# Ordering of the row-centering writes into the shared gate buffer in the MLP front end (ACT against PE and the vector engine)

A Trainium2 kernel in raw Bass, reviewed for correctness before it was run.

## The reference

~~~python
import numpy as np
import jax
import jax.numpy as jnp
def _softmax(x, axis=-1):
    return jax.nn.softmax(x, axis=axis)
def _gelu(x):
    return jax.nn.gelu(x, approximate=True)
def _silu(x):
    return jax.nn.silu(x)
def _sigmoid(x):
    return jax.nn.sigmoid(x)
def _layernorm(x, axis=-1, eps=1e-05):
    m = jnp.mean(x, axis=axis, keepdims=True)
    v = jnp.var(x, axis=axis, keepdims=True)
    return (x - m) / jnp.sqrt(v + eps)
def _scatter_add(tgt, idx, src, axis=0):
    return tgt.at[idx].add(src)
def _segment_sum(src, seg, n):
    return jax.ops.segment_sum(src, seg, n)
kernel_name = 'mk_flamingo_gated_d1_seqx_r4_45ef9e'
def setup_inputs(seed: int=0):
    np.random.seed(seed)
    _w = jnp.asarray
    def _rec_inputs():
        import jax
        import jax.numpy as jnp
        _rk = jax.random.key(seed)
        x = 2.818e-05 + 1 * jax.random.normal(jax.random.fold_in(_rk, 1), (4, 512, 512), jnp.float32)
        _lenS = 512 - jax.random.randint(jax.random.fold_in(_rk, 7), (4,), 0, max(1, 512 // 4) + 1, jnp.int32)
        _lenS2 = 512 - jax.random.randint(jax.random.fold_in(_rk, 8), (4,), 0, max(1, 512 // 4) + 1, jnp.int32)
        _ctx_1024P = jax.random.normal(jax.random.fold_in(_rk, 11), (4, 16, 256), jnp.float32)
        _ctx_1024c = jax.random.dirichlet(jax.random.fold_in(_rk, 511), 0.3 * jnp.ones((16,), jnp.float32), (4, 512))
        _ctx_1024t = jnp.einsum('bsk,bkd->bsd', _ctx_1024c, _ctx_1024P)
        _ctx_1024t = _ctx_1024t * jax.lax.rsqrt(jnp.mean(jnp.square(_ctx_1024t)) + 1e-12) * 0.953939
        ctx_1024 = 7.22013e-05 + 1.00017 * (_ctx_1024t + 0.3 * jax.random.normal(jax.random.fold_in(_rk, 611), (4, 512, 256), jnp.float32))
        _g = jax.random.normal(jax.random.fold_in(_rk, 9001), (2, 1), jnp.float32)
        _g = jnp.sign(_g) * jnp.maximum(jnp.abs(_g), 1.0) + (_g == 0) * 1.0
        g_xattn = _g[0]
        g_ffn = _g[1]
        return (x, ctx_1024, g_xattn, g_ffn)
    x, ctx_1024, g_xattn, g_ffn = _rec_inputs()
    def _L0_xattn_setup():
        import jax, jax.numpy as jnp
        import numpy as np
        B_, L_, D_MODEL = (4, 512, 256)
        D_STATE, D_CONV, EXPAND = (16, 4, 2)
        D_INNER = EXPAND * D_MODEL
        DT_RANK = (D_MODEL + 15) // 16
        def silu(x):
            return x * jax.nn.sigmoid(x)
        key = jax.random.key(seed)
        ks = jax.random.split(key, 10)
        f32 = jnp.float32
        hidden_states = jax.random.normal(ks[0], (B_, L_, D_MODEL), dtype=f32)
        z = jax.random.normal(ks[1], (B_, D_INNER, L_), dtype=f32)
        in_proj_w = jax.random.normal(ks[2], (D_INNER, D_MODEL), dtype=f32) * 0.02
        conv_w = jax.random.normal(ks[3], (D_INNER, 1, D_CONV), dtype=f32) * 0.1
        conv_b = jax.random.normal(ks[4], (D_INNER,), dtype=f32) * 0.02
        x_proj_w = jax.random.normal(ks[5], (DT_RANK + 2 * D_STATE, D_INNER), dtype=f32) * 0.02
        dt_proj_w = jax.random.uniform(ks[6], (D_INNER, DT_RANK), dtype=f32, minval=-DT_RANK ** (-0.5), maxval=DT_RANK ** (-0.5))
        dt = jnp.exp(jax.random.uniform(ks[7], (D_INNER,), dtype=f32, minval=np.log(0.001), maxval=np.log(0.1)))
        dt_proj_b = jnp.log(jnp.expm1(dt))
        A_log = jnp.log(jnp.broadcast_to(jnp.arange(1, D_STATE + 1, dtype=f32), (D_INNER, D_STATE)))
        D = jnp.ones((D_INNER,), f32)
        return {'hidden_states': hidden_states, 'z': z, 'in_proj_w': in_proj_w, 'conv_w': conv_w, 'conv_b': conv_b, 'x_proj_w': x_proj_w, 'dt_proj_w': dt_proj_w, 'dt_proj_b': dt_proj_b, 'A_log': A_log, 'D': D}
    _L0_xattn_all = _L0_xattn_setup()
    _L0_xattn_in = {k: v for k, v in _L0_xattn_all.items() if k in ('in_proj_w', 'conv_w', 'conv_b', 'x_proj_w', 'dt_proj_w', 'dt_proj_b', 'A_log', 'D')}
    del _L0_xattn_all
    def _L0_ffn_setup():
        import jax, jax.numpy as jnp
        import numpy as np
        N_EMBD = 512
        D_FF = 4 * N_EMBD
        BATCH, SEQ = (4, 512)
        EPS = 1e-05
        def rmsnorm(x):
            return x * jax.lax.rsqrt(jnp.mean(x * x, axis=-1, keepdims=True) + 1e-06)
        def activation_quant(x):
            scale = 127.0 / jnp.clip(jnp.max(jnp.abs(x), axis=-1, keepdims=True), EPS, None)
            return jnp.clip(jnp.round(x * scale), -128, 127) / scale
        def weight_quant(w):
            scale = 1.0 / jnp.clip(jnp.mean(jnp.abs(w)), EPS, None)
            return jnp.clip(jnp.round(w * scale), -1, 1) / scale
        def bitlinear(x, w):
            xn = rmsnorm(x)
            xq = xn + jax.lax.stop_gradient(activation_quant(xn) - xn)
            wq = w + jax.lax.stop_gradient(weight_quant(w) - w)
            return jnp.einsum('bsi,oi->bso', xq, wq)
        key = jax.random.key(seed)
        k0, k1, k2, k3 = jax.random.split(key, 4)
        x = jax.random.normal(k0, (BATCH, SEQ, N_EMBD), dtype=jnp.float32)
        s_in = 1.0 / np.sqrt(N_EMBD)
        s_ff = 1.0 / np.sqrt(D_FF)
        w1 = jax.random.normal(k1, (D_FF, N_EMBD), dtype=jnp.float32) * s_in
        w2 = jax.random.normal(k2, (D_FF, N_EMBD), dtype=jnp.float32) * s_in
        w3 = jax.random.normal(k3, (N_EMBD, D_FF), dtype=jnp.float32) * s_ff
        return {'x': x, 'w1': w1, 'w2': w2, 'w3': w3}
    _L0_ffn_all = _L0_ffn_setup()
    _L0_ffn_in = {k: v for k, v in _L0_ffn_all.items() if k in ('w1', 'w2', 'w3')}
    del _L0_ffn_all
    return {'x': x, 'ctx_1024': ctx_1024, 'g_xattn': g_xattn, 'g_ffn': g_ffn, 'L0_xattn_in_proj_w': _L0_xattn_in['in_proj_w'], 'L0_xattn_conv_w': _L0_xattn_in['conv_w'], 'L0_xattn_conv_b': _L0_xattn_in['conv_b'], 'L0_xattn_x_proj_w': _L0_xattn_in['x_proj_w'], 'L0_xattn_dt_proj_w': _L0_xattn_in['dt_proj_w'], 'L0_xattn_dt_proj_b': _L0_xattn_in['dt_proj_b'], 'L0_xattn_A_log': _L0_xattn_in['A_log'], 'L0_xattn_D': _L0_xattn_in['D'], 'L0_ffn_w1': _L0_ffn_in['w1'], 'L0_ffn_w2': _L0_ffn_in['w2'], 'L0_ffn_w3': _L0_ffn_in['w3']}
def reference(x, ctx_1024, g_xattn, g_ffn, L0_xattn_in_proj_w, L0_xattn_conv_w, L0_xattn_conv_b, L0_xattn_x_proj_w, L0_xattn_dt_proj_w, L0_xattn_dt_proj_b, L0_xattn_A_log, L0_xattn_D, L0_ffn_w1, L0_ffn_w2, L0_ffn_w3):
    import jax
    import jax.numpy as jnp
    def _L0_xattn_ref(hidden_states, z, in_proj_w, conv_w, conv_b, x_proj_w, dt_proj_w, dt_proj_b, A_log, D):
        import jax, jax.numpy as jnp
        import numpy as np
        B_, L_, D_MODEL = (4, 512, 256)
        D_STATE, D_CONV, EXPAND = (16, 4, 2)
        D_INNER = EXPAND * D_MODEL
        DT_RANK = (D_MODEL + 15) // 16
        def silu(x):
            return x * jax.nn.sigmoid(x)
        Bsz, L, _ = hidden_states.shape
        d_inner, _, d_conv = conv_w.shape
        dt_rank = dt_proj_w.shape[1]
        d_state = A_log.shape[1]
        x = jnp.einsum('bld,ed->bel', hidden_states, in_proj_w)
        xc = jax.lax.conv_general_dilated(x, conv_w, window_strides=(1,), padding=[(d_conv - 1, 0)], feature_group_count=d_inner, dimension_numbers=('NCH', 'OIH', 'NCH'))
        x = silu(xc + conv_b[None, :, None])
        x_dbl = jnp.einsum('bdl,ed->bel', x, x_proj_w)
        dt_low, Bm, Cm = jnp.split(x_dbl, [dt_rank, dt_rank + d_state], axis=1)
        dt = jnp.einsum('brl,dr->bdl', dt_low, dt_proj_w)
        dt = jax.nn.softplus(dt + dt_proj_b[None, :, None])
        A = -jnp.exp(A_log)
        dt_t = jnp.moveaxis(dt, -1, 0)
        B_t = jnp.moveaxis(Bm, -1, 0)
        C_t = jnp.moveaxis(Cm, -1, 0)
        u_t = jnp.moveaxis(x, -1, 0)
        def step(state, inp):
            d, b, c, u = inp
            dA = jnp.exp(d[..., None] * A)
            state = state * dA + (d * u)[..., None] * b[:, None, :]
            y = jnp.einsum('bdn,bn->bd', state, c)
            return (state, y)
        state0 = jnp.zeros((Bsz, d_inner, d_state), x.dtype)
        _, ys = jax.lax.scan(step, state0, (dt_t, B_t, C_t, u_t))
        y = jnp.moveaxis(ys, 0, 2)
        y = y + D[None, :, None] * x
        y = y * silu(z)
        return jnp.swapaxes(y, 1, 2)
    def _L0_ffn_ref(x, w1, w2, w3):
        import jax, jax.numpy as jnp
        import numpy as np
        N_EMBD = 512
        D_FF = 4 * N_EMBD
        BATCH, SEQ = (4, 512)
        EPS = 1e-05
        def rmsnorm(x):
            return x * jax.lax.rsqrt(jnp.mean(x * x, axis=-1, keepdims=True) + 1e-06)
        def activation_quant(x):
            scale = 127.0 / jnp.clip(jnp.max(jnp.abs(x), axis=-1, keepdims=True), EPS, None)
            return jnp.clip(jnp.round(x * scale), -128, 127) / scale
        def weight_quant(w):
            scale = 1.0 / jnp.clip(jnp.mean(jnp.abs(w)), EPS, None)
            return jnp.clip(jnp.round(w * scale), -1, 1) / scale
        def bitlinear(x, w):
            xn = rmsnorm(x)
            xq = xn + jax.lax.stop_gradient(activation_quant(xn) - xn)
            wq = w + jax.lax.stop_gradient(weight_quant(w) - w)
            return jnp.einsum('bsi,oi->bso', xq, wq)
        h = jax.nn.silu(bitlinear(x, w1)) * bitlinear(x, w2)
        return bitlinear(h, w3)
    x = x + jnp.tanh(g_xattn[0]) * _L0_xattn_ref(ctx_1024, _layernorm(x, axis=-1), L0_xattn_in_proj_w, L0_xattn_conv_w, L0_xattn_conv_b, L0_xattn_x_proj_w, L0_xattn_dt_proj_w, L0_xattn_dt_proj_b, L0_xattn_A_log, L0_xattn_D)
    x = x + jnp.tanh(g_ffn[0]) * _L0_ffn_ref(_layernorm(x, axis=-1), L0_ffn_w1, L0_ffn_w2, L0_ffn_w3)
    return x
_drawn_inputs = setup_inputs
def setup_inputs(seed=0):
    import zlib
    import numpy as np
    out = dict(_drawn_inputs(seed))
    spreads = {'L0_xattn_D': (1.0, 0.6)}
    factors = {'L0_xattn_conv_b': 3.946,
     'L0_xattn_x_proj_w': 8.0,
     'L0_xattn_dt_proj_w': 8.0,
     'L0_xattn_dt_proj_b': 8.0,
     'L0_xattn_A_log': 8.0}
    for name, (base, spread) in spreads.items():
        noise = np.random.default_rng([zlib.crc32(name.encode()), seed]).standard_normal(out[name].shape)
        drawn = base * np.exp(spread * noise) if base else spread * noise
        out[name] = jnp.asarray(drawn.astype(out[name].dtype))
    for name, factor in factors.items():
        out[name] = (out[name] * factor).astype(out[name].dtype)
    return out
~~~

## The kernel before

This version failed with a data race:

~~~text
RaceCondition: Single-core race (core 0)
WRITE(gbuf) without proper synchronization with prior op READ(gbuf) which is PE instruction #1254, but this WRITE is only synchronized with PE instructions through #1253.
Prior Instruction I-4177 :  PE Matmult out=[dt.float32@da0_set:[[1024, 128], [1, 128]]] in=[dt.float32@ident_set:[[128, 128], [1, 128]], dt.float32@gbuf_set+128:[[2048, 128], [1, 128]]] start_tensor_calc=True stop_tensor_calc=True is_transpose=True tile_size=(128, 128) tile_position=(0, 0) 
Current Instruction I-2245 : ACT Activation wait:S[s_mlp_scalar]>=203 out=[dt.float32@gbuf_set:[[2048, 128], [1, 512]]] in=[dt.float32@room_set:[[6912, 128], [1, 512]], dt.float32@sm_set+198:[[256, 128], [1, 1]], 1, 0] func=ActivationFunctionType.Identity  update:S[s_mlp_scalar]++1
~~~

Parts that the change does not touch are left out, as marked.

~~~python
from contextlib import ExitStack
import concourse.bass as bass
from concourse import mybir
from concourse.alu_op_type import AluOpType as ALU
ACT = mybir.ActivationFunctionType
AX = mybir.AxisListType
F32 = mybir.dt.float32
BF16 = mybir.dt.bfloat16
U8 = mybir.dt.uint8
P = 128
NB, L, DM = 4, 512, 512
DC = 256
NS, RANK = 16, 16
NE = DM // P
KC = DC // P
FF = 2048
KF = FF // P
NCH = FF // 512
TAPS = 4
WCOLS = DM * FF // P
GN = 2
STEPS = NS // GN
PER = NE * STEPS
ALL = NB * PER
NH = 6
LEAD = 4
MAGIC = 12582912.0
FRONT = {1: 1, 2: 9, 3: 17}
ROWS = RANK + 2 * NS
WC = 2048
NW = 3 * WCOLS // WC
# ... lines 32 to 34 left out
LAST = tile_slot(NB * NE - 1) + 10
# ... lines 36 to 48 left out
def build(nc, book, x, ctx_t, in_w, xp_w, dt_w, weights, consts, out):
    u_dram = nc.dram_tensor("u_scratch", [NB, P, NE, L], F32).ap()
    dt_dram = nc.dram_tensor("dt_scratch", [NB, P, NE, L], F32).ap()
    du_dram = nc.dram_tensor("du_scratch", [NB, P, NE, L], F32).ap()
    bc_dram = nc.dram_tensor("bc_scratch", [NB, 2 * NS, L], F32).ap()
    with ExitStack() as ctx:
        def sb(name, shape, dt=F32):
            return ctx.enter_context(nc.sbuf_tensor(name, shape, dt))
        def sem(name):
            return ctx.enter_context(nc.semaphore(name))
# ... lines 59 to 74 left out
        dbank = [ctx.enter_context(nc.psum_tensor(f"da{i}", [P, GN, L], F32)) for i in range(2)]
        bank_y, bank_a, bank_b, bank_t = [ctx.enter_context(nc.psum_tensor(f"bank_{n}", [P, 512], F32))
# ... lines 77 to 136 left out
        PV, PA, PG = line("prep_vector"), line("prep_scalar"), line("prep_pool")
        FV, FA, FP = line("front_vector"), line("front_scalar"), line("front_tensor")
        GV, GA, GP = line("softplus_vector"), line("softplus_scalar"), line("dt_proj_tensor")
        ZV, ZA, ZG = line("z_vector"), line("z_scalar"), line("z_pool")
        WV, WA, WP = line("weight_vector"), line("weight_scalar"), line("weight_tensor")
        YV, YP = line("turn_vector"), line("turn_tensor")
        MV, MA, MP, MG = line("mlp_vector"), line("mlp_scalar"), line("mlp_tensor"), line("mlp_pool")
# ... lines 144 to 304 left out
            v.wait_ge(*ZV.now())
            ZV.did(v.tensor_scalar(zbias_h, zbias, 0.5, None, ALU.mult), "scales")
        def z_slot(i):
            b, q = i // NE, i % NE
            return 7 + STEPS * q if b == 0 else PER * b + 6 + 6 * q
        def z_scalar(act, i):
            b, q = i // NE, i % NE
            if i == 0:
                act.wait_ge(*ZV.of("scales"))
            if q == 0 and b:
                act.wait_ge(*d_x.of(b))
            if b:
                act.wait_ge(*MP.of(("xT", i - NE)))
                if i > NE:
                    act.wait_ge(*MV.of(("g", i - NE - 1, NCH - 1)))
            elif i < NE - 1:
                act.wait_ge(*FV.of(("u", q + 1, NE - 1)))
            else:
                act.wait_ge(*ZV.of(("zz", i - 1)))
            act.activation(gbuf[:, q, :], xin[:, q, :], ACT.Identity, bias=zbias[:, i:i + 1], scale=rstd[:, i:i + 1])
            ZA.did(act.activation((bank_a if b else bank_b)[:, :], xin[:, q, :], ACT.Tanh,
                                  bias=zbias_h[:, i:i + 1], scale=rstd_h[:, i:i + 1]), ("z", i))
        def z_vector(v, i):
            b, q = i // NE, i % NE
            v.wait_ge(*ZA.of(("z", i)))
            ZV.did(v.scalar_tensor_tensor(out=gbuf[:, q, :], in0=(bank_a if b else bank_b)[:, :], scalar=1.0,
                                          in1=gbuf[:, q, :], op0=ALU.add, op1=ALU.mult), ("zz", i))
        def gate(v, g):
            v.wait_ge(s_sum, STEPS * (g + 1))
            v.wait_ge(*ZV.of(("zz", g)))
            v.tensor_tensor(gbuf[:, g % NE, :], bank_y[:, :], gbuf[:, g % NE, :], ALU.mult).then_inc(s_gate, 1)
        def sum_slot(i):
            return 6 + 3 * i // 2
        def sum_stage(i):
            return (1, 2, 0)[i % 3]
        def round_slot(i):
            return 26 + i if i < 8 else (36, 37, 38, 41)[i - 8]
        def sign_slot(i):
            return round_slot(i) + 1
        def round_stage(i):
            return (0, 3, 4, 5, 6, 0, 3, 4, 0, 3, 4, 0)[i]
        def place_before(i):
            return (None, None, None, None, None, 0, 1, 2, 5, 6, 7, 8)[i]
        def weight_sum(act, i):
            s = stage[sum_stage(i)]
            act.wait_ge(*d_stage[sum_stage(i)].of(("sum", i)))
            WA.did(act.activation(s, s, ACT.Abs, accum_out=wsum[:, i:i + 1]), ("sum", i))
        def weight_sum_vector(v, i):
            v.wait_ge(*d_stage[sum_stage(i)].of(("sum", i)))
            WV.did(v.tensor_reduce(wsum[:, i:i + 1], stage[sum_stage(i)], AX.X, ALU.add, apply_absolute_value=True),
                   ("sum", i))
        def weight_total(pe):
            pe.wait_ge(*WA.of(("sum", NW - 2)))
            pe.wait_ge(*WV.of(("sum", NW - 1)))
            pe.wait_ge(*GV.of(("du", NB - 1, NE - 1)))
            WP.did(pe.matmul(bank_t[:, 0:NW], ones[:, :], wsum, start=True, stop=True), "total")
        def weight_mean(v):
            v.wait_ge(*WP.of("total"))
            WV.did(v.reduce_sum(wtot, bank_t[:, 0:NW].rearrange("p (a b) -> p a b", a=3), AX.X), "mean")
            v.wait_ge(*WV.now())
            WV.did(v.tensor_scalar(wmean, wtot, 1.0 / (DM * FF), 1e-5, ALU.mult, ALU.max))
            v.wait_ge(*WV.now())
            WV.did(v.reciprocal(winv, wmean))
            v.wait_ge(*PA.of("gates"))
            WV.did(v.tensor_scalar(gx_h, gates[:, 0:1], 0.5, None, ALU.mult))
            WV.did(v.tensor_scalar(m1h, wmean[:, 0:1], 0.5 / 127.0, None, ALU.mult))
            WV.did(v.tensor_scalar(m1, wmean[:, 0:1], 1.0 / 127.0, None, ALU.mult))
            WV.did(v.tensor_scalar(m2, wmean[:, 1:2], 1.0 / 127.0, None, ALU.mult))
            WV.did(v.tensor_scalar(m12h, wmean[:, 0:1], wmean[:, 1:2], 0.5 / (127.0 * 127.0), ALU.mult, ALU.mult))
            WV.did(v.scalar_tensor_tensor(out=g3d, in0=wmean[:, 2:3], scalar=1.0 / 127.0, in1=gates[:, 1:2],
                                          op0=ALU.mult, op1=ALU.mult))
            v.wait_ge(*WV.now())
        def weight_round(v, i):
            s = stage[round_stage(i)]
            v.wait_ge(*d_stage[round_stage(i)].of(("round", i)))
            WV.did(v.tensor_scalar(s, s, winv[:, i // 4:i // 4 + 1], MAGIC, ALU.mult, ALU.add), ("round", i))
        def weight_sign(act, i):
            act.wait_ge(*WV.of(("round", i)))
            if i == 0:
                act.wait_ge(*d_dtw.of(("dtw", NB - 1)))
                act.wait_ge(*d_duw.of(("duw", NB - 1)))
                act.wait_ge(*d_uw.of(("uw", NB - 1)))
                act.wait_ge(*d_bw.of(("bw", NB - 1)))
            c = i % 4
            WA.did(act.activation(wq[:, i // 4, c * WC:(c + 1) * WC], stage[round_stage(i)], ACT.Sign, bias=nmagic),
                   ("sign", i))
        def times_b(g_, k):
            b, q, s = where(k)
            g = k // STEPS
            if k >= NH:
                g_.wait_ge(s_sum, k - NH + 1)
            if s == 0:
                if g < 2:
                    g_.wait_ge(*GV.of(("du", 0, g)))
                else:
                    g_.wait_ge(*d_q[g % 2].of(g))
            if q == 0:
                g_.wait_ge(*d_bb[s].of(b))
            g_.tensor_tensor(hh[k % NH][:, :, :], du2[:, g % 2, :].unsqueeze(1).to_broadcast([P, GN, L]),
                             bb[:, s * GN:(s + 1) * GN, :], ALU.mult).then_inc(s_m1, 1)
        def exp(act, k):
            b, q, s = where(k)
            g = k // STEPS
            if k >= 2:
                act.wait_ge(s_scan, k - 1)
            else:
                act.wait_ge(*PV.of("zeros"))
            if k == 0:
                act.wait_ge(*PV.of("a_neg"))
            if s == 0:
                if g < 2:
                    act.wait_ge(*GA.of(("dt", 0, g)))
                else:
                    act.wait_ge(*d_q[g % 2].of(g))
            for j in range(GN):
                ins = act.activation(dbank[k % 2][:, j, 1:L], dt2[:, g % 2, 1:L], ACT.Exp,
                                     scale=a_neg[:, q, s * GN + j:s * GN + j + 1])
            ins.then_inc(s_exp, 1)
        def scan(v, k):
            v.wait_ge(s_m1, k + 1)
            v.wait_ge(s_exp, k + 1)
            h = hh[k % NH][:, :, :].rearrange("p a b -> p (a b)")
            v.tensor_tensor_scan(h, dbank[k % 2][:, :, :].rearrange("p a b -> p (a b)"), h, 0.0,
                                 ALU.mult, ALU.add).then_inc(s_scan, 1)
        def times_c(g_, k):
            b, q, s = where(k)
            g_.wait_ge(s_scan, k + 1)
            if q == 0:
                g_.wait_ge(*d_cc[s].of(b))
            g_.tensor_tensor(hh[k % NH][:, :, :], hh[k % NH][:, :, :], cc[:, s * GN:(s + 1) * GN, :],
                             ALU.mult).then_inc(s_m2, 1)
        def sums(pe, k):
            b, q, s = where(k)
            g = k // STEPS
            if s == 0:
                if g:
                    pe.wait_ge(s_gate, g)
                else:
                    pe.wait_ge(*PV.of("diag_d"))
                if g < 2:
                    pe.wait_ge(*FA.of(("u", 0, g)))
                else:
                    pe.wait_ge(*d_q[g % 2].of(g))
                pe.matmul(bank_y[:, :], diag_d[:, q, :], u2[:, g % 2, :], start=True, stop=False).then_inc(s_seed, 1)
            pe.wait_ge(s_m2, k + 1)
            for j in range(GN):
                mm = pe.matmul(bank_y[:, :], ident[:, :], hh[k % NH][:, j, :], start=False,
                               stop=(s == STEPS - 1 and j == GN - 1))
            mm.then_inc(s_sum, 1)
        def turn_bank(b, t):
            return bank_t if b < NB - 1 else (bank_t, dbank[0][:, 0, :], dbank[0][:, 1, :], dbank[1][:, 0, :])[t]
        def turn_tensor(pe, b, t):
            if t == 0:
                pe.wait_ge(s_gate, NE * (b + 1))
                if b:
                    pe.wait_ge(*MV.of(("out", NE * b - 1)))
                else:
                    pe.wait_ge(*WV.of("mean"))
            elif b < NB - 1:
                pe.wait_ge(*YV.of(("x", b, t - 1)))
            for d in range(NE):
                mm = pe.transpose(turn_bank(b, t)[:, d * P:(d + 1) * P], gbuf[:, d, t * P:(t + 1) * P], ident[:, :])
            YP.did(mm, ("t", b, t))
        def turn_vector(v, b, t):
            v.wait_ge(*YP.of(("t", b, t)))
            if b:
                v.wait_ge(*d_out[t].of(NE * (b - 1) + t))
            YV.did(v.scalar_tensor_tensor(out=x2[:, t, :], in0=turn_bank(b, t)[:, :], scalar=gx_h,
                                          in1=xin[:, t, :], op0=ALU.mult, op1=ALU.add), ("x", b, t))
        w1q = wq[:, 0, :].rearrange("p (k n) -> p k n", k=NE)
        w2q = wq[:, 1, :].rearrange("p (k n) -> p k n", k=NE)
        w3q = wq[:, 2, :].rearrange("p (k n) -> p k n", k=KF)
        def at_end(i):
            return i // NE == NB - 1
        def bank_ab(i, c):
            return (dbank[0][:, 0, :], dbank[0][:, 1, :]) if at_end(i) and c % 2 else (bank_a, bank_b)
        def bank_x(i):
            return bank_y if at_end(i) else bank_t
        def bank_h(i, g):
            return dbank[1][:, 0, :] if at_end(i) and g % 2 else bank_t
        def bank_g(i):
            return dbank[1][:, 1, :] if at_end(i) else bank_t
        def h_at(i):
            return hbuf_end if at_end(i) and i % 2 else hbuf
        def stats_vector(v, i):
            t = i % NE
            v.wait_ge(*YV.of(("x", i // NE, t)))
            MV.did(v.bn_stats(st6[:, t, :], x2[:, t, :]), ("st", i))
        def aggr_vector(v, i):
            t = i % NE
            v.wait_ge(*MV.of(("st", i)))
            MV.did(v.bn_aggr(mv[:, t, :], st6[:, t, :]), ("mv", i))
        def center_scalar(act, i, n):
            t = i % NE
            act.wait_ge(*MV.of(("mv", i + n - 1)))
            if i == 0:
                act.wait_ge(*PV.of("consts"))
            MA.did(act.activation(v1[:, t:t + n], mv[:, t:t + n, 1], ACT.Identity, bias=tiny, scale=1.0 + 1e-6),
                   ("v1", i))
            MA.did(act.activation(nm[:, t:t + n], mv[:, t:t + n, 0], ACT.Copy, scale=-1.0))
            act.wait_ge(*MA.now())
            for j in range(n):
                ins = act.activation(gbuf[:, t + j, :], x2[:, t + j, :], ACT.Identity, bias=nm[:, t + j:t + j + 1])
            MA.did(ins, ("xc", i))
        def cfac_pool(g_, i, n):
            t = i % NE
            g_.wait_ge(*MA.of(("v1", i)))
            MG.did(g_.tensor_tensor(cfac[:, t:t + n], v1[:, t:t + n], nhalf[:, 0:n], ALU.pow), ("cfac", i))
        def rows_vector(v, i, n):
            t = i % NE
            v.wait_ge(*MA.of(("xc", i)))
            MV.did(v.tensor_reduce(am[:, t:t + n], gbuf[:, t:t + n, :], AX.X, ALU.max, apply_absolute_value=True))
            v.wait_ge(*MG.of(("cfac", i)))
            v.wait_ge(*MV.now())
            for j in range(t, t + n):
                c = slice(j, j + 1)
                MV.did(v.tensor_scalar(amx[:, c], am[:, c], cfac[:, c], 1e-5, ALU.mult, ALU.max))
            v.wait_ge(*MV.now())
            MV.did(v.reciprocal(ri[:, t:t + n], amx[:, t:t + n]))
            for j in range(t, t + n):
                c = slice(j, j + 1)
                MV.did(v.tensor_scalar(sah[:, c], amx[:, c], m1 if at_end(i) else m1h, None, ALU.mult), ("sah", i + j - t))
            v.wait_ge(*MV.now())
            for j in range(t, t + n):
                c = slice(j, j + 1)
                MV.did(v.tensor_scalar(cs[:, c], ri[:, c], cfac[:, c], 127.0, ALU.mult, ALU.mult), ("cs", i + j - t))
            for j in range(t, t + n):
                c = slice(j, j + 1)
                if at_end(i):
                    MV.did(v.tensor_scalar(kk[:, c], amx[:, c], m2, None, ALU.mult))
                else:
                    MV.did(v.tensor_scalar(kk[:, c], amx[:, c], amx[:, c], m12h, ALU.mult, ALU.mult))
            v.wait_ge(*MV.now())
            for j in range(t, t + n):
                c = slice(j, j + 1)
                MV.did(v.tensor_scalar(k2[:, c], kk[:, c], kk[:, c], 1.0 / FF, ALU.mult, ALU.mult), ("k2", i + j - t))
        def xr_scalar(act, i):
            b, t = i // NE, i % NE
            act.wait_ge(*MV.of(("cs", i)))
            if i:
                act.wait_ge(*MP.of(("xT", i - 1)))
            MA.did(act.activation(xr, gbuf[:, t, :], ACT.Identity, bias=magic, scale=cs[:, t:t + 1]), ("xr", i))
        def xt_tensor(pe, i):
            pe.wait_ge(*MA.of(("xr", i)))
            if not at_end(i) and i % NE >= 2:
                pe.wait_ge(*MV.of(("out", i - 2)))
            elif i % NE:
                pe.wait_ge(*MA.of(("xqT", i - 1)))
            else:
                pe.wait_ge(*YV.of(("x", i // NE, NE - 1)))
            for k in range(NE):
                mm = pe.transpose(bank_x(i)[:, k * P:(k + 1) * P], xr[:, k * P:(k + 1) * P], ident[:, :])
            MP.did(mm, ("xT", i))
        def xqt_scalar(act, i):
            act.wait_ge(*MP.of(("xT", i)))
            if i >= 2:
                act.wait_ge(*MP.of(("b", i - 2, NCH - 1)))
            MA.did(act.activation(xqT[i % 2].rearrange("p a b -> p (a b)"), bank_x(i)[:, :], ACT.Identity,
                                  bias=nmagic), ("xqT", i))
        def ab_tensor(pe, i, c):
            a, b_ = bank_ab(i, c)
            if c == 0:
                pe.wait_ge(*MA.of(("xqT", i)))
                if i == 0:
                    pe.wait_ge(*WA.of(("sign", 7)))
                if i // NE < NB - 1:
                    pe.wait_ge(*ZV.of(("zz", i + NE)))
            if at_end(i):
                before = (i, c - 2) if c >= 2 else (i - 1, c + 2) if i % NE else (i - 1, NCH - 1)
            else:
                before = (i, c - 1) if c else (i - 1, NCH - 1)
            if before[0] >= 0 and at_end(before[0]):
                pe.wait_ge(*MA.of(("th", *before)))
            elif before[0] >= 0:
                pe.wait_ge(*MV.of(("g", *before)))
            for k in range(NE):
                mm = pe.matmul(a[:, :], xqT[i % 2][:, k, :], w1q[:, k, c * 512:(c + 1) * 512],
                               start=(k == 0), stop=(k == NE - 1))
            MP.did(mm, ("a", i, c))
            if before[0] >= 0:
                pe.wait_ge(*MV.of(("h", *before)))
            for k in range(NE):
                mm = pe.matmul(b_[:, :], xqT[i % 2][:, k, :], w2q[:, k, c * 512:(c + 1) * 512],
                               start=(k == 0), stop=(k == NE - 1))
            MP.did(mm, ("b", i, c))
        def tanh_scalar(act, i, c):
            act.wait_ge(*MP.of(("a", i, c)))
            if c == 0:
                act.wait_ge(*MV.of(("sah", i)))
            if c >= 2:
                act.wait_ge(*MA.of(("sq", i, c - 2)))
            elif i:
                act.wait_ge(*MA.of(("sq", i - 1, c + 2)))
            elif c == 0:
                act.wait_ge(*WA.of(("sign", 10)))
            MA.did(act.activation(th[c % 2], bank_ab(i, c)[0][:, :], ACT.Silu if at_end(i) else ACT.Tanh,
                                  scale=sah[:, i % NE:i % NE + 1]), ("th", i, c))
        def gated_vector(v, i, c):
            a, b_ = bank_ab(i, c)
            v.wait_ge(*MA.of(("th", i, c)))
            if not at_end(i):
                MV.did(v.scalar_tensor_tensor(out=th[c % 2], in0=th[c % 2], scalar=1.0, in1=a[:, :],
                                              op0=ALU.add, op1=ALU.mult), ("g", i, c))
                v.wait_ge(*MV.now())
            v.wait_ge(*MP.of(("b", i, c)))
            if i == 0 and c == 0:
                v.wait_ge(*WA.of(("sign", 9)))
            if h_at(i) is hbuf and i % NE == 0 and i:
                v.wait_ge(*MP.of(("hT", i - 1, c)))
            elif at_end(i) and i % NE >= 2:
                v.wait_ge(*MP.of(("hT", i - 2, c)))
            elif not at_end(i) and i:
                v.wait_ge(*MP.of(("hT", i - 1, c)))
            MV.did(v.tensor_tensor(h_at(i)[:, c, :], th[c % 2], b_[:, :], ALU.mult), ("h", i, c))
        def square_scalar(act, i, c):
            act.wait_ge(*MV.of(("h", i, c)))
            if c == 0 and i:
                act.wait_ge(*MV.of(("ss", i - 1)))
            MA.did(act.activation(th[c % 2], h_at(i)[:, c, :], ACT.Square, accum_out=ssq[:, c:c + 1]), ("sq", i, c))
        def peak_vector(v, i, half):
            v.wait_ge(*MV.of(("h", i, 2 * half + 1)))
            MV.did(v.tensor_reduce(amh[:, half:half + 1], h_at(i)[:, 2 * half:2 * half + 2, :].rearrange(
                "p a b -> p (a b)"), AX.X, ALU.max, apply_absolute_value=True), ("peak", i, half))
        def scales_vector(v, i, part):
            t = i % NE
            if part == 0:
                v.wait_ge(*MV.of(("peak", i, 1)))
                MV.did(v.tensor_reduce(am1, amh, AX.X, ALU.max))
                v.wait_ge(*MA.of(("sq", i, NCH - 1)))
                MV.did(v.reduce_sum(ss1, ssq, AX.X), ("ss", i))
                v.wait_ge(*MV.now())
                MV.did(v.tensor_scalar(v2, ss1, k2[:, t:t + 1], 1e-6, ALU.mult, ALU.add), ("v2", i))
            if part == 1:
                v.wait_ge(*MG.of(("rh", i)))
                MV.did(v.tensor_scalar(rk, rh, kk[:, t:t + 1], None, ALU.mult))
                v.wait_ge(*MV.now())
                MV.did(v.tensor_scalar(amhx, am1, rk, 1e-5, ALU.mult, ALU.max))
                v.wait_ge(*MV.now())
                MV.did(v.reciprocal(ri2, amhx))
                MV.did(v.tensor_scalar(fin, amhx, g3d, None, ALU.mult), ("fin", i))
                v.wait_ge(*MV.now())
                MV.did(v.tensor_scalar(csh, ri2, rk, 127.0, ALU.mult, ALU.mult), ("csh", i))
        def hq_scalar(act, i, half):
            if half == 0:
                act.wait_ge(*MV.of(("csh", i)))
            h = h_at(i)[:, 2 * half:2 * half + 2, :].rearrange("p a b -> p (a b)")
            MA.did(act.activation(h, h, ACT.Identity, bias=magic, scale=csh), ("hq", i, half))
        def hq_pool(g_, i, half):
            if half == 0:
                g_.wait_ge(*MV.of(("csh", i)))
            h = h_at(i)[:, 2 * half:2 * half + 2, :].rearrange("p a b -> p (a b)")
            MG.did(g_.tensor_scalar(h, h, csh, MAGIC, ALU.mult, ALU.add), ("hq", i, half))
        def ht_tensor(pe, i, g):
            pe.wait_ge(*(MG if at_end(i) else MA).of(("hq", i, g // 2)))
            if at_end(i):
                if g >= 2:
                    pe.wait_ge(*MA.of(("hqT", i, g - 2)))
                elif i % NE:
                    pe.wait_ge(*MA.of(("hqT", i - 1, g + 2)))
                else:
                    pe.wait_ge(*YV.of(("x", NB - 1, NE - 1)))
            elif g:
                pe.wait_ge(*MA.of(("hqT", i, g - 1)))
            elif i % NE < NE - 1:
                pe.wait_ge(*MA.of(("xqT", i + 1)))
            else:
                pe.wait_ge(*MV.of(("out", i - 1)))
            for j in range(4):
                mm = pe.transpose(bank_h(i, g)[:, j * P:(j + 1) * P], h_at(i)[:, g, j * P:(j + 1) * P], ident[:, :])
            MP.did(mm, ("hT", i, g))
        def hqt_scalar(act, i, g):
            act.wait_ge(*MP.of(("hT", i, g)))
            if g == 0 and i:
                act.wait_ge(*MP.of(("o", i - 1)))
            MA.did(act.activation(hqT[:, 4 * g:4 * g + 4, :].rearrange("p a b -> p (a b)"), bank_h(i, g)[:, :],
                                  ACT.Identity, bias=nmagic), ("hqT", i, g))
        def out_tensor(pe, i):
            pe.wait_ge(*MA.of(("hqT", i, NCH - 1)))
            if i == 0:
                pe.wait_ge(*WA.of(("sign", NW - 1)))
            if at_end(i) and i % NE:
                pe.wait_ge(*MV.of(("out", i - 1)))
            for f in range(KF):
                mm = pe.matmul(bank_g(i)[:, :], hqT[:, f, :], w3q[:, f, :], start=(f == 0), stop=(f == KF - 1))
            MP.did(mm, ("o", i))
        def out_vector(v, i):
            t = i % NE
            v.wait_ge(*MP.of(("o", i)))
            MV.did(v.scalar_tensor_tensor(out=x2[:, t, :], in0=bank_g(i)[:, :], scalar=fin, in1=x2[:, t, :],
                                          op0=ALU.mult, op1=ALU.add), ("out", i))
        TILES = range(NB * NE)
        def x_rows(b):
            return x[b].rearrange("(e p) f -> p e f", p=P)
        with nc.Block() as block:
            @block.sync
            def _(sp):
                def load_stage(n, src, mark):
                    d_stage[n].did(sp.dma_start(stage[n], src), mark)
                def load_x_rows(n, b):
                    d_stage[n].did(sp.dma_start(stage[n].rearrange("p (e f) -> p e f", e=NE), x_rows(b)), ("x", b))
                def weight_part(i):
# ... lines 706 to 1060 left out
def kernel(**inputs):
# ... lines 1062 to 1083 left out
    for known in (False, True):
        book["known"] = known
        nc = bacc.Bacc("TRN2", target_bir_lowering=False, num_devices=1)
        args = [nc.dram_tensor(n, list(a.shape), F32, kind="ExternalInput").ap() for n, a in arrays.items()]
        out = nc.dram_tensor("out", [NB, L, DM], F32, kind="ExternalOutput").ap()
# ... lines 1089 to 1092 left out
~~~

## The change

`center_scalar` subtracts the row mean from the residual rows in `x2` and stores the result in `gbuf`, which earlier held the gated scan output that PE transposes into `x2`. The change makes ACT wait until PE has finished the last of the block's four turn transposes before it overwrites any row of `gbuf`. The last block can then centre its first tile early while its turn outputs sit in separate PSUM banks, and the reported conflict on `gbuf` is closed.

~~~diff
--- before.py
+++ after.py
@@ -501,8 +501,9 @@
                 act.wait_ge(*PV.of("consts"))
             MA.did(act.activation(v1[:, t:t + n], mv[:, t:t + n, 1], ACT.Identity, bias=tiny, scale=1.0 + 1e-6),
                    ("v1", i))
             MA.did(act.activation(nm[:, t:t + n], mv[:, t:t + n, 0], ACT.Copy, scale=-1.0))
+            act.wait_ge(*YP.of(("t", i // NE, NE - 1)))
             act.wait_ge(*MA.now())
             for j in range(n):
                 ins = act.activation(gbuf[:, t + j, :], x2[:, t + j, :], ACT.Identity, bias=nm[:, t + j:t + j + 1])
             MA.did(ins, ("xc", i))
~~~

## The check

The check is the build for the chip, then a run in the instruction-level simulator with its race detector on. The run must end, and the outputs must be finite and agree with the reference within bounds. The ways it can end:

A. it passes
B. a data race: two accesses to the same memory (SBUF, PSUM or DRAM) that nothing orders, a PSUM bank conflict among them
C. a semaphore race: a wait that different increments can meet, or an increment or clear that is not ordered with a wait and can change what the wait sees
D. deadlock or hang: instructions wait on each other for ever, whether the build finds the cycle, the simulator stops, or the run times out
E. NaN or inf turns up in an output or on the way
F. wrong values: finite, but they differ from the reference by more than the check allows
G. a read of memory that was never written or still holds another tile's data, or an access out of bounds
H. the build refuses the kernel: no space, an operand or instruction that the hardware rules do not allow, or a check of the builder such as low-precision accumulation
I. the chip stops the program with an error

## The review, before the run

**The reported conflict.** `turn_tensor` reads `gbuf[:, d, t*P:(t+1)*P]` for every `d`, so each of the four turns reads all four rows of `gbuf`. `center_scalar` overwrites `gbuf[:, t + j, :]`.

The old ordering ran `mv(i+n-1)` ← `st` ← `YV ("x", b, t)` ← `YP ("t", b, t)`. It therefore covered turns only up to that of tile `i+n-1`.

The wait value 203 gives the call shape. Each tile of blocks 0 to 2 makes 16 `MA` increments: xr 1, xqT 1, th 4, sq 4, hq 2, hqT 4. Twelve tiles make 192, and three centering calls of three increments make 9, for 201. Then `v1` and `nm` of tile 12 give 203. Blocks 0 to 2 thus each centre once, which fits `n=4`. The last block starts with `n=1`, because the write was ordered only up to the end of turn 0.

**Does the new wait close it?** `YP.of(("t", i // NE, NE - 1))` is attached to the last transpose of turn 3. PE completes in order, so all 16 transposes of the block are covered for any `n`. The V writes to `gbuf` in `gate` are covered too, through `s_gate` and PE. The wait stands before the loop that writes `gbuf`, and `MA.now()` still names the `nm` write.

**Deadlock from the new wait.**
- In blocks 0 to 2, `mv(i+3)` already implies turn 3, so the wait adds nothing.
- In block 3, turns 1 to 3 have no wait of their own. They use both halves of `dbank[0]`, and `dbank[1][:, 0, :]`.
- `xt_tensor(12)` waits on `YV ("x", 3, 3)`, so turn 3 must already precede it on PE. No PE work that needs `xc(12)` can come before turn 3 unless the old order was already stuck.
- The mark exists for every block, and the two-pass build resolves references across engines.

**Tail the earlier run never reached (tiles 12 to 15).**
- `bank_y`: its last reader is `gate(15)`, and PE waits `s_gate` ≥ 16. Later tiles wait on `xqT(i-1)`. Safe.
- `bank_ab`: tile 12 chunk 0 waits `g(11,3)` and `h(11,3)`. Chunk 1 takes `dbank[0]`, whose turn readers are covered by `x(3,3)`. After that `before` is two chunks back with `th` and `h`, and `(i-1, c+2)` picks the same parity. Safe.
- `bank_h`: tile 12 waits `x(3,3)`, then `hqT(i,g-2)` or `hqT(i-1,g+2)`. Safe.
- `bank_g` is `dbank[1][:, 1, :]`. The scans end before `s_gate` 16, and later tiles wait `out(i-1)`. Safe.
- `hbuf`: tile 12 waits `hT(11,c)`. Tiles 14 and 15 wait `hT(i-2,c)`. Tile 13 is the first use of `hbuf_end`, whose storage is not shown. V is by then ordered behind all scan work.
- `th`: `sq(i,c-2)` or `sq(i-1,c+2)`, and `sq` itself waits `h`. Safe.
- `xr`, `xqT`, `hqT`, `ssq`: guarded by `xT(i-1)`, `b(i-2,3)`, `o(i-1)` and `ss(i-1)`.
- `v1`, `nm`, `cfac`, `sah`, `cs`, `kk`, `k2`: a split into one tile and the rest touches disjoint columns, and the `sah`, `cs` and `k2` marks are made per tile.
- `csh`: Pool's `hq(i,1)` reads it and V rewrites it after `MG ("rh", i+1)`. This is safe if Pool issues `rh(i+1)` after `hq(i,1)`, the natural order.

**Numerics.** At the end `h' = silu(a·amx·m1)·b` with `kk = amx·m2`. Elsewhere `h' = (1+tanh)·a·b` with `kk = amx²·m12h`. Both give the reference's `h`. `k2 = kk²/FF` and `fin = amhx·g3d` follow. `v1 = var(1+1e-6)+tiny` folds layernorm into rmsnorm correctly. Quantised values up to 127 are exact in bf16.

**Least trusted.** The last block's issue order lies in lines not shown. `fin`, `amh` and `csh` are single buffers. If V issued `scales_vector(13, 1)` before `out_vector(12)`, tile 12 would take the wrong `fin`, and the race detector would not see it, since `scales_vector` waits on `MV.now()` after it writes `fin`. Nothing visible suggests that order, and the change does not touch it.

Chances: A 77%, B 8%, C 1%, D 4%, E 1%, F 6%, G 1%, H 1%, I 1%.

Forecast: A

## The result

The version passed the check. It also gave the right result on a Trainium2 chip.

## Why

**The reported conflict, read from the message.** The prior read takes `gbuf` at offset 128 and writes `da0_set` at its start. In `turn_tensor` that is `d` = 0, `t` = 1, and `turn_bank` sends a turn to `dbank[0][:, 0, :]` only when `b` is NB - 1. So the reader is the first transpose of turn 1 in the last block. The write starts at offset 0 and is 512 wide, which is row 0 of `gbuf`.

Each turn reads `gbuf[:, d, t * P:(t + 1) * P]` for all four `d`. Row 0 is therefore needed by turns 0 to 3, not by turn 0 alone.

**Why the old waits were short.** `center_scalar` waited on `("mv", i + n - 1)`. That mark follows `st`, which follows `("x", b, t)`, which follows `("t", b, t)`. By itself it covers turns only through the last tile of the call. The detector's line "only synchronized with PE instructions through #1253", with the next read at #1254, fits a first call of one tile that is covered through turn 0.

**What orders it now.** `act.wait_ge(*YP.of(("t", i // NE, NE - 1)))` names the mark put on the last transpose of turn 3. PE finishes in order, so all 16 transposes of the block have read `gbuf` before the loop writes any row. The wait does not depend on `n`. It stands ahead of the only `gbuf` write in the function, and `MA.now()` still covers the `nm` write that the loop uses as bias.

The vector engine's writes in `gate` are covered as well: `s_gate` releases turn 0, and the new wait comes after the turns.

**Why no cycle appears.** In the last block, PE's turns 1 to 3 wait on nothing of their own, because `elif b < NB - 1` excludes that block. The first PE work that needs the centred rows is `xt_tensor` for that block's first tile. It waits on `YV.of(("x", i // NE, NE - 1))`, which itself needs turn 3, so turn 3 must come earlier in PE's stream. ACT waits for PE work that does not depend on ACT's centring.

In the first three blocks a call over all four tiles already implies turn 3, and the new wait adds nothing. That those calls take four tiles is inferred from the wait value 203: 12 tiles of 16 increments, three calls of three, then two more.

**Later reuse of `gbuf`.** `z_scalar` rewrites a row for the next block only after `("xT", i - NE)`. That follows `xr`, the last reader of the row, and `xr` follows `cs`, which follows the row maximum.

**Slips that would have mattered (not run).**
- Waiting on `("t", i // NE, t + n - 1)` would restore the old, short cover.
- Putting the wait after the loop would leave the write unordered.
- If last-block turns also waited on `("x", b, t - 1)`, a cycle could form. It would need the vector engine's stream to place `rows_vector` before `turn_vector` of turn 2. `rows_vector` would wait for ACT's `xc`, ACT for PE's turn 3, and PE for that later `turn_vector`.

**What the evidence settles.** The failing run and the passing one differ by one line, so that line closes the reported race. The run before stopped at the race and gives no values. The passing run shows no fault in the rest of the last block, but not which guard there is the tightest. The cost of the wait is not shown.

## On a chip

The check ran in a simulator; on the chip the engines are independent processors with clocks of their own, and unsynchronised access to one memory is a real hazard (the Trainium skill, "Trainium Architecture — The Big Picture"). This version also gave the right result on a Trainium2 chip, and the code shows the `gbuf` order resting on a semaphore rather than on timing; how many chip runs there were is not shown.

## The review in hindsight

The forecast was right. The step that decided it was noting that "each of the four turns reads all four rows of `gbuf`", and then that the new mark sits on the last transpose, so it covers every turn "for any `n`".

The deadlock check was sound too: `xt_tensor` for the last block's first tile already needs turn 3, so no PE work that depends on the centring can stand ahead of it.

The review placed the failure in the last block by counting 203 increments. The message gives this more directly: the transpose writes `da0_set`, and `turn_bank` uses that bank only in the last block. The count agrees with it.

The doubt over the single `fin`, `amh` and `csh` buffers was a fair one, since the issue order lies in lines left out. The passing comparison shows no fault there.

## What to carry to other kernels

When a transposing reader takes a slice of every row, the end of its first step frees no row at all; a writer of a whole row must wait until the last step has read that row. When a batched call is cut into smaller ones to start earlier, check again every wait that was implied by the batch's last index. For each added wait, look for work of the awaited engine that stands before the mark and depends on the waiter. Match a race message's tensor name and offset to the loop indices before judging the fix.
